# A change to a kernel

A Trainium2 kernel in raw Bass. Each change is traced through the code before it is run; then its result is given, and at the end why.

## The inputs

From the reference program:

~~~python
kernel_name = 'mk_vit_tower_postln_d4_tok_img256_r4_822c09'
~~~

The reference program's inputs, by name, type and shape:

~~~text
x: float32 [16, 3, 96, 96]
L0_tok_W: float32 [64, 768]
L0_tok_b: float32 [64]
L0_attn_ln_w: float32 [64]
L0_attn_ln_b: float32 [64]
L0_attn_Wu: float32 [64, 128]
L0_attn_bu: float32 [128]
L0_attn_Wv: float32 [64, 128]
L0_attn_bv: float32 [128]
L0_attn_Wbase: float32 [64, 128]
L0_attn_bbase: float32 [128]
L0_attn_q_w: float32 [1, 128]
L0_attn_q_b: float32 [1, 128]
L0_attn_k_w: float32 [1, 128]
L0_attn_k_b: float32 [1, 128]
L0_attn_w_rel: float32 [2047]
L0_attn_Wo: float32 [128, 64]
L0_attn_bo: float32 [64]
L0_ffn_gate_w: float32 [64, 8]
L0_ffn_gate_b: float32 [8]
L0_ffn_w1: float32 [8, 64, 256]
L0_ffn_b1: float32 [8, 256]
L0_ffn_w2: float32 [8, 256, 64]
L0_ffn_b2: float32 [8, 64]
L1_attn_nu_log: float32 [64]
L1_attn_theta_log: float32 [64]
L1_attn_gamma_log: float32 [64]
L1_attn_B_re: float32 [64, 64]
L1_attn_B_im: float32 [64, 64]
L1_attn_C_re: float32 [64, 64]
L1_attn_C_im: float32 [64, 64]
L1_ffn_router_w: float32 [8, 64]
L1_ffn_w1: float32 [8, 64, 64]
L1_ffn_b1: float32 [8, 64]
L1_ffn_w2: float32 [8, 64, 64]
L1_ffn_b2: float32 [8, 64]
L2_attn_Wq: float32 [64, 64]
L2_attn_Wk: float32 [64, 64]
L2_attn_Wv: float32 [64, 64]
L2_attn_Wo: float32 [64, 64]
L2_ffn_gamma: float32 [64]
L2_ffn_beta: float32 [64]
L2_ffn_Wr: float32 [64, 8]
L2_ffn_br: float32 [8]
L2_ffn_W1: float32 [8, 64, 128]
L2_ffn_b1: float32 [8, 128]
L2_ffn_W2: float32 [8, 128, 64]
L2_ffn_b2: float32 [8, 64]
L3_attn_W: float32 [64, 64]
L3_ffn_W1: float32 [64, 256]
L3_ffn_b1: float32 [256]
L3_ffn_Wg: float32 [256, 8]
L3_ffn_bg: float32 [8]
L3_ffn_Wd: float32 [8, 256, 64]
L3_ffn_bd: float32 [8, 64]
~~~

## The kernel

This version passes the check below. Parts that the changes do not touch are left out, as marked.

~~~python
from contextlib import ExitStack
import numpy as np
import concourse.bass as bass
from concourse import mybir
ALU = mybir.AluOpType
ACT = mybir.ActivationFunctionType
AX = mybir.AxisListType.X
F32 = mybir.dt.float32
BF16 = mybir.dt.bfloat16
I16, I32 = mybir.dt.int16, mybir.dt.int32
P = 128
IMAGES, SIDE, PATCH, CHANNELS = 16, 96, 16, 3
POS = (SIDE // PATCH) ** 2
TOK = IMAGES * POS
D = 64
HALF = TOK // 2
TT, NT = 96, HALF // 96
PER = IMAGES // 2
IN_K = CHANNELS * PATCH * PATCH // P
E = 8
CAP = -(-5 * TOK // (4 * E))
MPE = 1024
HEADS, DH, TOP = 4, 16, 8
SPAD = 40
QT = 5
LAST, HALF_KEYS = QT - 1, POS // 2
SCORE_UNITS = [(j, g) for j in (0, 1) for g in range(j + 1)] + [(LAST, s) for s in range(3)] \
    + [(j, g) for j in (2, 3) for g in range(j + 1)]
FT = 5
NEG = -1.0e30
EPS = 1e-5
FMAX = 3.4028234e38
PI = float(np.pi)
WIDTHS = [
# ... lines 35 to 48 left out
OFF = {}
# ... lines 50 to 53 left out
WCOLS = _at
GROUPS = {"tok": ("tok_w", "gamma_log"), "a0": ("bu", "bo_row"), "f0": ("gate_w", "w1_0"), "f0b": ("w2_0", "w2_0"),
          "cen": ("lru_c1", "b2_2"), "r1": ("lru_b1", "w1_1"), "r2": ("wq2", "w1_2"), "r3": ("W3", "Wd")}
CONST_WIDTHS = [("ident", P), ("ident2", P), ("centre", P), ("mean", 2), ("rope_c", POS), ("rope_s", POS), ("sign", 1),
                ("first", E), ("slot_id", E)]
COFF = {}
# ... lines 60 to 63 left out
CCOLS = _at
BCONST_WIDTHS = [("ones_tri", 2 * TT), ("ident", P), ("id2", D), ("selk", (QT + 1) * P), ("slot_base", 2 * NT * E)]
BOFF = {}
# ... lines 67 to 70 left out
BCOLS = _at
SEL1, SEL2 = 2 * E * P, E * P
SLOT_STEP = 1024
SAT = 3.3895313892515355e38
LIMIT_A = 2.0 ** -64
LIMIT_B = 0.5 * (1 + 2.0 ** -20) * 2.0 ** 64 / SAT
SEMS = """tok_w const bconst sels maskk patch0 patch1 patch2 patch3 patch4 patch5
w_a0 w_f0 w_f0b w_cen w_r1 w_r2 w_r3
zero3 rows_c wo_c cen_c wr_gam wr_bet_mm wr_bet rows_zero still topped replaced filled idrep
iota0 rows0 x0_t x0_ready slot slot_b slot_in disp x0_parts xd_done xd_in z0 h0_dve h0_act ys_done ys_in
put gate0 gate0_b gate0_in back
acc sq xc var sd rs bc hp xn
dve_step act_step pool_step
lru_exp lru_ang lru_sin lru_tab
proj_base proj_base_sw proj_v proj_u silu_base silu_v silu_u rope_tab rope_in q_ready k_ready qk_done kern_ready ctx_done uc_ready
logits exp_in exp_out onehot counted comb_split comb_turned comb_t ctf_ready gates z_done act_out gated y_done
guarded
lru_u lru_w
k_done q_done v2_done q_hi q_rest q_mid q_low q_parts k_parts k_bcast v2_ready score_mm score_red late_keys late_keys_in top_in top_out top_sum sub2 exp2_out norm2
prob2 prob2_t prob2_copied ctx2_done ctx2_ready
x3_done x3_ready s3_done h3_t h3_copied exp3_in exp3_out p3_ready p3_t p3_copied0 p3_copied1
h3_ready y3_done comb3_done wd_c logits3_T logits3_in bias3 bias3_c bias3_split hres hres_in tile3 ss
out_act out_dve stored""".split()
def tower(nc, patches, weights, consts, bconsts, sels, maskk, iota, rows0, bias3, scratch, out):
    with ExitStack() as ctx:
        def sb(name, shape, dt=F32):
            return ctx.enter_context(nc.sbuf_tensor(name, shape, dt))
        S = {n: ctx.enter_context(nc.semaphore(n)) for n in SEMS}
        X = sb("patch_sb", [P, IN_K, TOK])
        WT = sb("weights_sb", [P, WCOLS])
        CT = sb("consts_sb", [P, CCOLS])
        BT = sb("bconsts_sb", [P, BCOLS], BF16)
        SL = sb("selectors", [P, SEL1 + SEL2], BF16)
        def w(name, rows=P, r0=0):
            a, b = OFF[name]
            return WT[r0:r0 + rows, a:b]
        def c(name, rows=P, r0=0):
            a, b = COFF[name]
            return CT[r0:r0 + rows, a:b]
        def cb(name, rows=P, r0=0):
            a, b = BOFF[name]
            return BT[r0:r0 + rows, a:b]
        HP = sb("h", [P, HALF])
        XN = sb("xn", [P, HALF])
        XC = sb("centred", [P, HALF])
        SQ = sb("squares", [P, HALF])
        SD = sb("std", [P, 4 * NT])
        WRG, BRC = sb("router2_gamma", [P, 2 * E]), sb("router2_bias", [TT, E])
        RS = sb("rstd", [TT, 4 * NT])
# ... lines 120 to 123 left out
        V = sb("v_sb", [P, 8, P])
        RT = sb("rope_tables", [P, 4, POS])
        QP, QS, KP, KS = (sb(n, [P, TOK]) for n in ("qp", "qs", "kp", "ks"))
        QF, KF = sb("q_rot", [P, TOK]), sb("k_rot", [P, TOK])
        ST, KT = sb("s_biased", [P, 8, POS]), sb("kernel_T", [P, 8, POS])
        UC = sb("u_ctx", [P, TOK])
# ... lines 130 to 138 left out
        CTF = sb("combine_parts_T32", [P, HALF])
        idle_in = sb("idle_operand", [P, 512], BF16)
        RING, GRING = 8, 4
        HR = sb("hidden", [P, RING, 2, HALF])
        HG = sb("hidden_gated", [P, GRING, 2, HALF])
        DT = HR[0:CAP, :, :, :]
        SLOTS = E * CAP
        x_flat = X[:, :, :].rearrange("p k t -> p (k t)")
        x_bf = x_flat.bitcast(BF16)
        DS = [x_bf[0:TT, i * SLOTS:(i + 1) * SLOTS] for i in range(2 * NT)]
        in_x, n_x = NT * SLOTS, 2 * NT * D
        XR = x_flat[0:TT, in_x:in_x + n_x].rearrange("p (i d) -> p i d", d=D)
        XP = [x_bf[0:TT, 2 * (in_x + n_x) + j * n_x:2 * (in_x + n_x) + (j + 1) * n_x].rearrange("p (i d) -> p i d", d=D)
              for j in range(3)]
        IO = sb("slot_iota", [TT, SLOTS], I16)
        BR0 = sb("bias0_row", [P, E * D])
        XK = sb("x0_tok", [TT, 2 * NT, D])
        slot = sb("slot_of_token", [TT, 2 * NT])
        SLB = KP[:, :].rearrange("p (h n) -> p h n", h=2)
        XD = sb("x0_slots", [P, SLOTS // 2])
        HD = [[x[:, 0:4 * CAP] for x in pair] for pair in ((U, B1), (B2, UC))]
        YP, YN = (x[0:CAP, 0:E * D].rearrange("p (s f) -> p s f", s=2) for x in (KS, QP))
        YS = QF[0:CAP, 0:E * D].rearrange("p (e d) -> p e d", d=D)
        PB = QS[:, 0:HALF]
        RY, RX = sb("guard_y", [P, HALF]), sb("limits_y", [P, HALF])
# ... lines 164 to 170 left out
        ua, ub = sb("lru_ua", [P, TOK]), sb("lru_ub", [P, TOK])
        wst = sb("lru_state", [P, TOK])
        WC, WS = sb("lru_wc", [P, TOK]), sb("lru_ws", [P, TOK])
        QA = sb("q_parts12", [P, QT * P], BF16)
        QB = sb("q_part3_sel", [P, (QT + 1) * P], BF16)
        q2b = sb("q2_tmp", [D, QT * P], BF16)
        qres = sb("q_rest", [P, QT * P])
        KB = sb("k_parts_img", [P, POS * D], BF16)
        k1f = sb("k_rest", [TT, NT * P])
        kp3 = sb("k_parts_tok", [TT, 3, NT * P], BF16)
        SC = sb("scores", [P, QT, HEADS, SPAD])
        REP = sb("scores_rest", [P, QT, HEADS, SPAD])
        PR = sb("probs", [P, QT, HEADS, 64])
        top = sb("top8", [P, QT, HEADS, 8])
        X1 = X[:, :, :].rearrange("p k t -> p (k t)")
        SE = X1[:, 0:QT * HEADS * SPAD].rearrange("p (j h s) -> p j h s", j=QT, h=HEADS)
        TE = X1[:, QT * HEADS * SPAD:QT * HEADS * (SPAD + 8)].rearrange("p (j h s) -> p j h s", j=QT, h=HEADS)
        CUT = ((0, 3, 24), (3, QT, SPAD))
        d20 = [sb(f"row_stat{i}", [P, QT * HEADS]) for i in range(2)]
        PT = sb("probs_T", [P, 2, QT * P])
        VB = sb("v_blockdiag", [P, 2, IMAGES, 2 * DH])
        CX = sb("ctx2_sb", [P, HALF])
        XT = sb("x3_T", [P, HALF])
# ... lines 194 to 196 left out
        ET = sb("probs3_T", [POS, 8, P])
        HB = sb("h_by_image", [POS, PER, P])
        HH = HR[:, 0:2, :, :].rearrange("p c h n -> p c (h n)")
        BR = sb("bias3_rows", [65, E * D])
# ... lines 201 to 203 left out
        YM = X[:, :, :].rearrange("p k t -> p (k t)")[:, 0:FT * (E + 1) * D].rearrange("p (i d e) -> p i d e", e=E + 1, d=D)
        def pieces3(q):
            return ((0, D // 2), (D // 2, D)) if q >= FT - 2 else ((0, D),)
        def y3(q, a, b):
            bank = (4, 0, 1, 2, 3)[q] if a == 0 else {FT - 2: G + 1, FT - 1: MB}[q]
            return PS[0:64 if q == 0 else P, bank, 0:(b - a) * E]
        LT = sb("logits3_T", [P, P + 64])
        R = sb("residual", [P, FT, D])
        R2, ss = sb("residual_sq", [P, FT, D]), sb("square_sums", [P, FT])
        O = sb("out_sb", [P, FT, D])
        warm = sb("table_warm", [1, 32])
        PS = ctx.enter_context(nc.psum_tensor("ps", [P, 8, 512], F32))
        ZA, ZB, G, YB, MB = 0, 2, 4, 6, 7
        def two(bank, rows=P, r0=0):
            return PS[r0:r0 + rows, bank:bank + 2, 0:HALF]
        def flat2(bank, n, rows=P):
            return PS[0:rows, bank:bank + 2, :].rearrange("p b f -> p (b f)")[:, 0:n]
        def halves(ap):
            return ap.rearrange("p (h n) -> p h n", h=2)
# ... lines 223 to 228 left out
        psCT = PS[0:8 * E, MB, 128:128 + HALF // 2].bitcast(BF16)
        def cols(t):
            return slice(t * TT, (t + 1) * TT)
        psQ = PS[:, ZB:ZB + 2, 0:320].rearrange("p h (j r) -> p h j r", j=QT)
        def slots(x):
            return x[:, :].rearrange("p (j h r) -> p h j r", j=QT, h=2)
        def key_rows(engine, part, h):
            at = 64 + part * IMAGES + h * PER
            engine.dma_start(KB[at:at + PER, :], kp3[:, part, h * NT * D:(h + 1) * NT * D]).then_inc(S["k_bcast"], 16)
        def strips(x):
            return x.rearrange("p (n t) -> p t n", t=NT)
        def in_strips(x):
            return x.rearrange("p (t n) -> p t n", t=NT)
        def rows(h):
            return slice(h * 64, h * 64 + 64)
        def img(b):
            return (b % 2) * 64, b // 2
        FFN = {1: E // 2, 2: E}
        BASE = {1: 0, 2: E // 2}
        CHUNKS = E // 2 + E
        GATE_AT = {1: [G, ZA, ZB, G], 2: [G, ZA, G, ZB, ZA, G, ZB, ZA]}
        def staged(x):
            return x.rearrange("p (g s f) -> p s g f", g=2, s=2)
# ... lines 252 to 254 left out
        def bias0(s, g, j):
            at = 2 * (4 * g + 2 * s) + j
            return w("b1_0")[:, at:at + 1]
        def token_ids():
            return SLB[0:CAP, :, :].rearrange("p h n -> p (h n)")
        def put_rows(engine, e):
            return engine.tensor_scalar(DT[:, e, :, :].rearrange("p h n -> p (h n)"), token_ids(),
                                        c("slot_id", CAP)[:, e:e + 1], None, ALU.is_equal)
# ... lines 263 to 265 left out
            def load(group, sem):
                a, b = OFF[GROUPS[group][0]][0], OFF[GROUPS[group][1]][1]
                sp.dma_start(WT[:, a:b], weights[:, a:b]).then_inc(S[sem], 16)
# ... lines 269 to 305 left out
        def _(pool):
            steps = [0]
            def link(ins):
                steps[0] += 1
                ins.then_inc(S["pool_step"], 1)
                pool.wait_ge(S["pool_step"], steps[0])
            def split_tokens():
                for h in range(2):
                    at = slice(h * NT, (h + 1) * NT)
                    pool.wait_ge(S["x0_ready"], (h + 1) * NT)
                    link(pool.tensor_copy(XP[0][:, at, :], XK[:, at, :]))
                    link(pool.tensor_tensor(XR[:, at, :], XK[:, at, :], XP[0][:, at, :], ALU.subtract))
                    link(pool.tensor_copy(XP[1][:, at, :], XR[:, at, :]))
                    pool.tensor_tensor(XP[2][:, at, :], XR[:, at, :], XP[1][:, at, :], ALU.subtract)\
                        .then_inc(S["x0_parts"], 1)
            def gates32(n):
                pool.wait_ge(S["comb_t"], n)
                pool.tensor_copy(CTF[0:8 * E, :], CT3[0:8 * E, :]).then_inc(S["ctf_ready"], 1)
# ... lines 324 to 356 left out
                n = min(known, POS - 1 - known)
                cz, sz = ck[:, known:known + 1], sk[:, known:known + 1]
                cj, sj = ck[:, 1:n + 1], sk[:, 1:n + 1]
                new = slice(known + 1, known + n + 1)
                link(pool.tensor_scalar(tt1[:, 0:n], sj, sz, None, ALU.mult))
                link(pool.tensor_scalar(tt2[:, 0:n], sj, cz, None, ALU.mult))
                link(pool.tensor_scalar(ck[:, new], cj, cz, None, ALU.mult))
                link(pool.tensor_scalar(sk[:, new], cj, sz, None, ALU.mult))
                link(pool.tensor_tensor(ck[:, new], ck[:, new], tt1[:, 0:n], ALU.subtract))
                link(pool.tensor_tensor(sk[:, new], sk[:, new], tt2[:, 0:n], ALU.add))
                known += n
            pool.tensor_scalar(Cin[:, :], ck[:, :], par[:, 3:4], None, ALU.mult).then_inc(S["lru_tab"], 1)
            pool.tensor_scalar(Sin[:, :], sk[:, :], par[:, 3:4], c("sign"), ALU.mult, ALU.mult).then_inc(S["lru_tab"], 1)
            pool.tensor_scalar(Cout[:, :], ck[:, :], c("sign"), None, ALU.mult).then_inc(S["lru_tab"], 1)
            pool.tensor_scalar(Sout[:, :], sk[:, :], -1.0, None, ALU.mult).then_inc(S["lru_tab"], 1)
            gates32(1)
            pool.wait_ge(S["bconst"], 16)
            pool.tensor_copy(KB[0:64, :].rearrange("p (s e) -> p s e", s=POS),
                             cb("id2", 64).unsqueeze(1).to_broadcast([64, POS, D])).then_inc(S["idrep"], 1)
            pool.wait_ge(S["idrep"], 1)
            pool.tensor_copy(QB[64:120, :], cb("selk", 56, 64)).then_inc(S["idrep"], 1)
            pool.wait_ge(S["idrep"], 2)
            pool.wait_ge(S["w_r2"], 16)
            pool.tensor_scalar(WRG[:, :], w("Wr"), w("gam2"), None, ALU.mult).then_inc(S["wr_gam"], 1)
            for a, b, keys in CUT:
                pool.wait_ge(S["topped"], b * HEADS)
                pool.tensor_tensor(SE[:, a:b, :, 0:keys].rearrange("p j h s -> p (j h) s"),
                                   SC[:, a:b, :, 0:keys].rearrange("p j h s -> p (j h) s"),
                                   top[:, a:b, :, 0].rearrange("p j h -> p (j h)").unsqueeze(2)
                                   .to_broadcast([P, (b - a) * HEADS, keys]), ALU.subtract).then_inc(S["sub2"], 1)
            pool.wait_ge(S["top_sum"], 1)
# ... lines 388 to 403 left out
        def _(pe):
            mm = pe.matmul
            def idle(n, bank):
                for _ in range(n):
                    mm(PS[:, bank, :], idle_in[:, 0:P], idle_in[:, :], start=True, stop=True)
            def variance(k):
                idle(2, ZA)
                pe.wait_ge(S["sq"], k + 1)
                for t in range(NT):
                    last = mm(psVar[:, 2 * t:2 * t + 2], SQ[:, cols(t)], c("mean"),
                              start=True, stop=True)
                last.then_inc(S["var"], 1)
            def broadcast(dst, at):
                for t in range(NT):
                    for h in range(2):
                        last = mm(dst[rows(h), cols(t)], RS[:, at + 2 * t + h:at + 2 * t + h + 1].to_broadcast([TT, D]),
                                  c("ident", TT)[:, 0:TT], start=True, stop=True)
                last.then_inc(S["bc"], 1)
            def spread(k):
                bank = {1: ZB, 4: MB}.get(k, ZA)
                idle(0 if k in (1, 3, 4) else 3, bank)
                pe.wait_ge(S["rs"], k + 1)
                broadcast(psBC, 0)
                idle(1 if k == 1 else 2, bank)
            def residual(name, stop=False):
                mm(psY, c(name), HP[:, :], start=True, stop=stop, skip_group_check=True)
            def logits(n, src, weight):
                for t in range(NT):
                    last = mm(PS[0:TT, MB, 2 * E * t:2 * E * (t + 1)], src[:, cols(t)], weight, start=True, stop=True)
                last.then_inc(S["logits"], 1)
            def ffn(n, src):
# ... lines 435 to 438 left out
                def up(ch):
                    z = ZA if ch % 2 == 0 else ZB
                    if ch >= 2:
                        pe.wait_ge(S["act_out"], BASE[n] + ch - 1)
                    for h in range(2):
                        last = mm(PS[:, z + h, 0:HALF], w1[rows(h), ch, :], src[rows(h), :], start=True, stop=True)
                    last.then_inc(S["z_done"], 1)
                def gate(g, bank, after=None):
                    if after is not None:
                        pe.wait_ge(S["gated"], BASE[n] + after + 1)
                    for h in range(2):
                        last = mm(PS[:, bank + h, 0:HALF], sel[:, g, h, :], CT3[:, :], start=True, stop=True)
                    last.then_inc(S["gates"], 1)
                def down(ch):
                    pe.wait_ge(S["gated"], BASE[n] + ch + 1)
                    for h in range(2):
                        last = mm(PS[rows(h), YB, 0:HALF], w2[:, ch, :], HG[:, ch % GRING, h, :],
                                  start=False, stop=(ch == chunks - 1), skip_group_check=True)
                    last.then_inc(S["y_done"], 1)
                def bias2(start):
                    pe.wait_ge(S["ctf_ready"], n)
                    mm(psY, w(f"b2_{n}"), CTF[:, :], start=start, stop=False, skip_group_check=True)
# ... lines 461 to 484 left out
                else:
                    gate(0, G)
                    up(6)
                    up(7)
                    pe.wait_ge(S["hp"], 6)
                    residual("ident")
                    pe.wait_ge(S["act_out"], BASE[2] + 7)
# ... lines 492 to 506 left out
            def before_down(s):
                mm(psS[s].rearrange("p (g f) -> p g f", g=2), ones[:, 0:CAP], staged(BR0[:, :])[:, s],
                   start=True, stop=False, skip_group_check=True)
            def experts0():
# ... lines 511 to 513 left out
                def dispatch(i):
                    pe.wait_ge(S["disp"], i + 1)
                    for j in range(3):
                        for g in range(2):
                            last = mm(psD[rows(g), :], XP[j][:, i, :], DS[i][:, g * slots:(g + 1) * slots],
                                      start=(i == j == 0), stop=(i == 2 * NT - 1 and j == 2), skip_group_check=True)
                    return last
                def up(s):
                    pe.wait_ge(S["xd_in"], s + 1)
                    for r in range(2):
                        for ch in range(2):
                            for g in range(2):
                                j = 2 * r + ch
                                last = mm(PS[:, 2 * s + g, j * CAP:(j + 1) * CAP], w1[rows(g), 2 * s + r, ch, :],
                                          XD[rows(g), (2 * s + r) * CAP:(2 * s + r + 1) * CAP],
                                          start=True, stop=True)
                    last.then_inc(S["z0"], 1)
                def down(s):
                    for r in range(2):
                        for g in range(2):
                            e = 4 * g + 2 * s + r
                            pe.wait_ge(S["h0_act" if g == 0 else "h0_dve"], 4 * s + 2 * r + 2)
                            for ch in range(2):
                                last = mm(psS[s][:, (2 * g + r) * D:(2 * g + r + 1) * D], HD[s][g][:, (2 * r + ch) * CAP:(2 * r + ch + 1) * CAP], w2[:, e, ch, :],
                                          start=False, stop=(ch == 1), skip_group_check=True)
                    last.then_inc(S["ys_done"], 1)
                def bring_back(s):
                    pe.wait_ge(S["ys_in"], s + 1)
                    for g in range(2):
                        for r in range(2):
                            e = 4 * g + 2 * s + r
                            pe.wait_ge(S["put"], 4 * s + 2 * g + r + 1)
                            for h in range(2):
                                last = mm(psBack[rows(h), :], YS[:, e, :], DT[:, e, h, :],
                                          start=(s == g == r == 0), stop=(s == g == r == 1), skip_group_check=True)
                    return last
# ... lines 550 to 560 left out
                last.then_inc(S["counted"], 1)
                pe.wait_ge(S["hp"], 2)
                before_down(1)
                idle(1, ZB)
# ... lines 565 to 640 left out
            pe.wait_ge(S["silu_u"], 1)
            pe.wait_ge(S["hp"], 1)
            residual("ident")
            pe.wait_ge(S["wo_c"], 1)
            mm(psY, w("bo_row"), ones[:, :], start=False, stop=False, skip_group_check=True)
# ... lines 646 to 651 left out
            last.then_inc(S["ctx_done"], 1)
            idle(4, MB)
            pe.wait_ge(S["uc_ready"], 1)
            for h in range(2):
# ... lines 656 to 658 left out
            variance(1)
            pe.wait_ge(S["xc"], 2)
            pe.wait_ge(S["w_f0"], 16)
            logits(0, XC, w("gate_w"))
            pe.wait_ge(S["rows0"], 16)
            before_down(0)
            idle(1, ZB)
            for t in range(NT):
                last = pe.transpose(PS[0:TT, ZA, t * P:(t + 1) * P], XC[:, cols(t)], c("ident"))
            last.then_inc(S["x0_t"], 1)
            spread(1)
            experts0()
            residual("ident")
            idle(2, ZA)
            pe.wait_ge(S["guarded"], 1)
            mm(psY, c("centre"), RY[:, :], start=False, stop=True, skip_group_check=True).then_inc(S["acc"], 1)
            variance(2)
            spread(2)
            pe.wait_ge(S["w_r1"], 16)
            pe.wait_ge(S["hp"], 3)
            for bank, name in ((ZA, "lru_b1"), (ZB, "lru_b2")):
                for h in range(2):
                    last = mm(PS[:, bank + h, 0:HALF], w(name)[rows(h), :], HP[rows(h), :], start=True, stop=True)
                last.then_inc(S["lru_u"], 1)
            pe.wait_ge(S["cen_c"], 1)
            residual("ident")
            idle(9, MB)
            for which, (name, src) in enumerate((("lru_c1", WC), ("lru_c2", WS))):
                pe.wait_ge(S["lru_w"], which + 1)
                for h in range(2):
                    last = mm(PS[rows(h), YB, 0:HALF], w(name), src[:, h * HALF:(h + 1) * HALF],
                              start=False, stop=(which == 1), skip_group_check=True)
            last.then_inc(S["acc"], 1)
            variance(3)
            pe.wait_ge(S["xc"], 4)
            logits(1, XC, w("router_w"))
            spread(3)
            pe.wait_ge(S["hp"], 4)
            ffn(1, HP)
            variance(4)
            pe.wait_ge(S["w_r2"], 16)
            pe.wait_ge(S["xc"], 5)
            for t in range(NT):
                last = mm(PS[0:TT, ZA, t * P:(t + 1) * P], XC[:, cols(t)], w("wk"), start=True, stop=True)
            last.then_inc(S["k_done"], 1)
            spread(4)
            pe.wait_ge(S["hp"], 5)
            for h in range(2):
                last = mm(PS[:, ZB + h, 0:HALF], w("wq2")[rows(h), :],
                          HP[rows(h), :].rearrange("p (b n) -> p n b", n=POS), start=True, stop=True)
                last = mm(PS[:, ZB + h, HALF:320], w("wq2")[rows(h), :],
                          HP[rows(h), :].rearrange("p (b n) -> p n b", n=POS)[:, 8 * LAST:POS], start=True, stop=True)
            last.then_inc(S["q_done"], 1)
            for b8 in range(PER):
                for hp in range(2):
                    for h in range(2):
                        last = mm(PS[hp * 64:hp * 64 + POS, G + h, b8 * 32:(b8 + 1) * 32],
                                  HP[rows(h), b8 * POS:(b8 + 1) * POS],
                                  w("wv2")[rows(h), hp * 32:(hp + 1) * 32], start=True, stop=True)
            last.then_inc(S["v2_done"], 1)
            residual("ident")
# ... lines 720 to 788 left out
            pe.wait_ge(S["wr_gam"], 1)
            pe.wait_ge(S["xc"], 6)
            logits(2, XC, WRG[:, :])
            idle(1, ZA)
            pe.wait_ge(S["rs"], 6)
            broadcast(psBC2, 2 * NT)
            broadcast(psY, 0)
# ... lines 796 to 800 left out
            pe.wait_ge(S["w_r3"], 16)
            pe.wait_ge(S["hp"], 7)
            mm(PS[:, ZB, 0:HALF], w("W3"), HP[:, :], start=True, stop=True).then_inc(S["x3_done"], 1)
            for b8 in range(PER):
                last = pe.transpose(PS[0:POS, G + b8 // 4, (b8 % 4) * P:(b8 % 4 + 1) * P],
# ... lines 806 to 833 left out
            spread(7)
            pe.wait_ge(S["hp"], 8)
            w13 = w("w1_3").rearrange("p (c f) -> p c f", c=2)
            for ch in range(2):
# ... lines 838 to 841 left out
            def n3(q):
                return 64 if q == 0 else P
            def tok3(q, ch):
                return HH[:, ch, 4 * P:TOK] if q == 0 else HH[:, ch, (q - 1) * P:q * P]
# ... lines 846 to 853 left out
            def bias(q, a=0, b=D):
                mm(y3(q, a, b), one3[:, 0:n3(q)], BD3[:, a * E:b * E], start=True, stop=False, skip_group_check=True)
            def part(q, ch, a=0, b=D):
                return mm(y3(q, a, b), tok3(q, ch), wd[:, ch, a * E:b * E], start=False, stop=(ch == 1),
                          skip_group_check=True)
            def logits_T(ch):
                for q in range(1, FT):
                    mm(PS[32 * (q - 1):32 * (q - 1) + E, MB, 0:P], w("Wg")[:, ch * E:(ch + 1) * E], tok3(q, ch),
                       start=False, stop=(ch == 1), skip_group_check=True)
                return mm(PS[0:E, MB, P:P + 64], w("Wg")[:, ch * E:(ch + 1) * E], tok3(0, ch),
                          start=False, stop=(ch == 1), skip_group_check=True)
# ... lines 865 to 886 left out
        def _(act):
            steps = [0]
            def link(ins):
                steps[0] += 1
                ins.then_inc(S["act_step"], 1)
                act.wait_ge(S["act_step"], steps[0])
            def square(k, sem, count):
                act.wait_ge(S[sem], count)
                if k == 4:
                    act.activation(in_strips(SQ[:, :]), strips(psY), ACT.Square).then_inc(S["sq"], 1)
                else:
                    act.activation(SQ[:, :], psY, ACT.Square).then_inc(S["sq"], 1)
                act.wait_ge(S["var"], k + 1)
                if k == 5:
                    act.activation(SD[0:TT, 2 * NT:4 * NT], psVar, ACT.Sqrt, bias=eps[0:TT, 1:2], scale=1.0 + EPS)\
                       .then_inc(S["sd"], 1)
                act.activation(SD[0:TT, 0:2 * NT], psVar, ACT.Sqrt, bias=eps[0:TT, 0:1]).then_inc(S["sd"], 1)
            tables = [0]
            def table(func):
                tables[0] += 1
                act.activation(warm[:, tables[0]:tables[0] + 1], warm[:, 0:1], func)
            def hidden(n, func, chunk):
                for ch in chunk:
                    at = BASE[n] + ch
                    act.wait_ge(S["z_done"], at + 1)
                    if at >= RING:
                        act.wait_ge(S["gated"], at - RING + 1)
                    act.activation(HR[:, at % RING, :, :], two(ZA if ch % 2 == 0 else ZB), func,
                                   bias=w(f"b1_{n}")[:, ch:ch + 1]).then_inc(S["act_out"], 1)
# ... lines 916 to 928 left out
            act.wait_ge(S["proj_base"], 1)
            act.activation(halves(B1[:, :]), two(ZA), ACT.Silu, bias=w("bbase")).then_inc(S["silu_base"], 1)
            act.wait_ge(S["proj_base_sw"], 1)
            act.activation(halves(B2[:, :]), two(G), ACT.Silu, bias=w("bbase_sw")).then_inc(S["silu_base"], 1)
            act.wait_ge(S["silu_base"], 2)
            for dst, src, nm_ in ((QP, B1, "q_%s"), (QS, B2, "q_%s_sw")):
# ... lines 935 to 939 left out
            act.wait_ge(S["proj_u"], 1)
            act.activation(halves(U[:, :]), two(YB), ACT.Silu, bias=w("bu")).then_inc(S["silu_u"], 1)
            table(ACT.Sqrt)
            square(1, "acc", 2)
            act.wait_ge(S["x0_t"], 1)
            act.wait_ge(S["rs"], 2)
            for h in range(2):
                for t in range(NT):
                    act.activation(XK[:, h * NT + t, :], PS[0:TT, ZA, t * P + h * D:t * P + (h + 1) * D], ACT.Copy,
                                   scale=RS[:, 2 * t + h:2 * t + h + 1]).then_inc(S["x0_ready"], 1)
            table(ACT.Exp)
            act.wait_ge(S["exp_in"], 1)
            act.activation(ex[0:TT, :, :], t8[0][0:TT, :, :], ACT.Exp).then_inc(S["exp_out"], 1)
            act.wait_ge(S["slot_b"], 1)
            act.activation(SLB[:, :, :], two(ZB), ACT.Copy).then_inc(S["slot_in"], 1)
            table(ACT.Sqrt)
            act.wait_ge(S["xd_done"], 1)
            for s in range(2):
                act.activation(XD[:, 2 * s * CAP:2 * (s + 1) * CAP], psD[:, 2 * s * CAP:2 * (s + 1) * CAP], ACT.Copy)\
                   .then_inc(S["xd_in"], 1)
            for s in range(2):
                act.wait_ge(S["z0"], s + 1)
                for j in range(4):
                    act.activation(HD[s][0][:, j * CAP:(j + 1) * CAP], PS[:, 2 * s, j * CAP:(j + 1) * CAP], ACT.Relu,
                                   bias=bias0(s, 0, j)).then_inc(S["h0_act"], 1)
            act.wait_ge(S["gate0_b"], 1)
            act.activation(PB[:, :], psPB, ACT.Copy).then_inc(S["gate0_in"], 1)
            square(2, "acc", 3)
            square(3, "acc", 4)
            table(ACT.Gelu)
            act.wait_ge(S["w_r1"], 16)
            act.wait_ge(S["exp_in"], 2)
            act.activation(m6[2][0:TT, :], m6[1][0:TT, :], ACT.Tanh, scale=0.5).then_inc(S["exp_out"], 1)
            hidden(1, ACT.Gelu, range(E // 2))
            table(ACT.Sqrt)
            square(4, "y_done", BASE[2])
            table(ACT.Exp)
            for part in range(3):
                act.wait_ge(S["k_parts"], part + 1)
                key_rows(act, part, 1)
            act.wait_ge(S["q_rest"], 1)
            act.activation(q2b[:, :], qres[0:64, :], ACT.Copy).then_inc(S["q_mid"], 1)
            act.activation(QA[64:128, :], qres[64:128, :], ACT.Copy).then_inc(S["q_low"], 1)
            act.wait_ge(S["v2_done"], 1)
            for hp in range(2):
                for h in range(2):
                    act.activation(VB[hp * 64:hp * 64 + POS, :, h * PER:(h + 1) * PER, hp * DH:(hp + 1) * DH],
                                   PS[hp * 64:hp * 64 + POS, G + h, 0:256].rearrange("p (b a d) -> p a b d", a=2, d=DH),
                                   ACT.Copy).then_inc(S["v2_ready"], 1)
            act.wait_ge(S["late_keys"], 1)
            act.activation(SC[0:96, LAST, :, HALF_KEYS:POS],
                           PS[0:96, MB, 0:HEADS * HALF_KEYS].rearrange("p (h s) -> p h s", h=HEADS), ACT.Copy)\
               .then_inc(S["late_keys_in"], 1)
            act.wait_ge(S["top_in"], 1)
# ... lines 994 to 998 left out
            act.wait_ge(S["prob2_t"], 2)
            act.activation(PT[:, 1, :], flat2(ZB, QT * P), ACT.Copy).then_inc(S["prob2_copied"], 1)
            act.wait_ge(S["ctx2_done"], 1)
            act.activation(CX[:, :].rearrange("p (b n) -> p b n", n=POS),
                           PS[:, MB, 0:PER * SPAD].rearrange("p (b n) -> p b n", n=SPAD)[:, :, 0:POS],
                           ACT.Copy).then_inc(S["ctx2_ready"], 1)
            square(5, "acc", 5)
            table(ACT.Gelu)
# ... lines 1007 to 1014 left out
            act.wait_ge(S["x3_done"], 1)
            act.activation(XT[:, :], PS[:, ZB, 0:HALF], ACT.Copy).then_inc(S["x3_ready"], 1)
            act.wait_ge(S["h3_t"], 1)
            act.activation(HB[:, :, :].rearrange("p b d -> p (b d)"), flat2(G, PER * P, POS), ACT.Copy)\
# ... lines 1019 to 1035 left out
            act.wait_ge(S["logits3_T"], 1)
            act.activation(LT[:, :], PS[:, MB, 0:P + 64], ACT.Copy).then_inc(S["logits3_in"], 1)
            table(ACT.Exp)
            act.wait_ge(S["exp_in"], 4)
            act.activation(ex[:, 0:FT, :], t8[0][:, 0:FT, :], ACT.Exp).then_inc(S["exp_out"], 1)
            act.wait_ge(S["hres"], 1)
            act.activation(YM[0:64, 0, :, E], PS[0:64, YB, 0:D], ACT.Copy).then_inc(S["hres_in"], 1)
            act.activation(YM[:, 1:FT, :, E].rearrange("p (h b) d -> p h b d", b=2),
                           PS[:, YB, D:D + 2 * P].rearrange("p (b h d) -> p h b d", b=2, h=2), ACT.Copy)\
               .then_inc(S["hres_in"], 1)
            table(ACT.Sqrt)
            def squares3(q):
                p = 64 if q == 0 else P
                act.wait_ge(S["tile3"], q + 1)
                act.activation(R2[0:p, q, :], R[0:p, q, :], ACT.Square, accum_out=ss[0:p, q:q + 1]).then_inc(S["ss"], 1)
            def root3(a, b):
                act.wait_ge(S["ss"], b)
                act.activation(SD[:, a:b], ss[:, a:b], ACT.Sqrt, bias=eps[:, 0:1], scale=1.0 / D).then_inc(S["sd"], 1)
            def out3(q):
                p = 64 if q == 0 else P
                act.activation(O[0:p, q, :], R[0:p, q, :], ACT.Copy, scale=m6[5][0:p, q:q + 1]).then_inc(S["out_act"], 1)
            for q in range(3):
                squares3(q)
            root3(0, 3)
            squares3(3)
            root3(3, 4)
            act.wait_ge(S["rs"], 9)
            for q in range(3):
                out3(q)
            act.wait_ge(S["rs"], 10)
            out3(3)
            squares3(4)
            root3(4, FT)
        @block.vector
        def _(dve):
            steps = [0]
            def step(ins):
                steps[0] += 1
                ins.then_inc(S["dve_step"], 1)
            def sync():
                dve.wait_ge(S["dve_step"], steps[0])
            def link(ins):
                step(ins)
                sync()
            def centre_rows(a, parts, groups, sem):
                x = WT[0:parts, a:a + groups * D].rearrange("p (g d) -> p g d", d=D)
                link(dve.tensor_reduce(csum[0:parts, 0:groups], x, AX, ALU.add))
                sums = csum[0:parts, 0:groups].unsqueeze(2).to_broadcast([parts, groups, D])
                dve.scalar_tensor_tensor(x, sums, -1.0 / D, x, ALU.mult, ALU.add).then_inc(S[sem], 1)
            def variance(k):
                dve.wait_ge(S["sq"], k + 1)
                if k == 4:
                    dve.tensor_copy(in_strips(XC[:, :]), strips(psY)).then_inc(S["xc"], 1)
                else:
                    dve.tensor_copy(XC[:, :], psY).then_inc(S["xc"], 1)
                dve.wait_ge(S["sd"], k + 1 if k < 5 else k + 2)
                n = 4 * NT if k == 5 else 2 * NT
                dve.reciprocal(RS[:, 0:n], SD[0:TT, 0:n]).then_inc(S["rs"], 1)
            def normalise(k, dst, sem, spread=psBC):
                dve.wait_ge(S["bc"], k + 1 if k < 5 else k + 2)
                dve.tensor_tensor(dst, XC[:, :], spread, ALU.mult).then_inc(S[sem], 1)
            def col(x, p, n):
                return x[0:p, 0:n].unsqueeze(2).to_broadcast([p, n, E])
            def t_(x, p, n):
                return x[0:p, 0:n, :]
            def top_first(dst, score, best, tmp, mxi, p, n):
                link(dve.tensor_tensor(t_(tmp, p, n), t_(score, p, n), col(best, p, n), ALU.is_equal))
                link(dve.tensor_tensor(t_(tmp, p, n), t_(tmp, p, n),
                                       c("first", p).unsqueeze(1).to_broadcast([p, n, E]), ALU.mult))
                link(dve.tensor_reduce(mxi[0:p, 0:n], t_(tmp, p, n), AX, ALU.max))
                if dst is not None:
                    link(dve.tensor_tensor(t_(dst, p, n), t_(tmp, p, n), col(mxi, p, n), ALU.is_equal))
            def turned_gates(n):
                dve.wait_ge(S["comb_turned"], n)
                dve.tensor_copy(CT3[0:8 * E, :], psCT).then_inc(S["comb_t"], 1)
                if n == 2:
                    normalise(5, HP[:, :], "hp", psY)
# ... lines 1113 to 1124 left out
                def mark(i):
                    step(dve.match_replace(kept[0:p, i, :], best[0:p, i, :], lg[0:p, i, :], 3 * NEG))
# ... lines 1127 to 1149 left out
            def gate_hidden(n):
                for ch in range(FFN[n]):
                    at = BASE[n] + ch
                    dve.wait_ge(S["act_out"], at + 1)
                    if at >= GRING:
                        dve.wait_ge(S["y_done"], at - GRING + 1)
                    dve.wait_ge(S["gates"], at + 1)
                    dve.tensor_tensor(HG[:, at % GRING, :, :], HR[:, at % RING, :, :], two(GATE_AT[n][ch]), ALU.mult)\
                       .then_inc(S["gated"], 1)
# ... lines 1159 to 1170 left out
            variance(0)
            dve.wait_ge(S["xc"], 1)
            step(dve.tensor_copy(HP[:, :], XC[:, :]))
            normalise(0, QF[:, 0:HALF], "hp")
            dve.wait_ge(S["hp"], 1)
            dve.tensor_scalar(XN[:, :], QF[:, 0:HALF], w("ln_w"), w("ln_b"), ALU.mult, ALU.add).then_inc(S["xn"], 1)
            dve.wait_ge(S["w_a0"], 16)
# ... lines 1178 to 1183 left out
            def imgs(x):
                return x[:, :].rearrange("p (b n) -> p b n", b=IMAGES)
            def parity(x):
                return x[:, :].rearrange("p (q a n) -> p a q n", a=2, n=POS)
            def each_image(table):
                return table.unsqueeze(1).to_broadcast([P, IMAGES, POS])
# ... lines 1190 to 1193 left out
            link(dve.tensor_tensor(imgs(KS), imgs(B2), each_image(RT[:, 1, :]), ALU.mult))
            dve.tensor_tensor(KF[:, :], KP[:, :], KS[:, :], ALU.add).then_inc(S["k_ready"], 1)
            dve.wait_ge(S["rope_in"], 1)
            dve.tensor_tensor(imgs(QP), imgs(QP), tab_c, ALU.mult).then_inc(S["q_ready"], 1)
# ... lines 1198 to 1217 left out
            def router(n, scaled):
                p, k = TT, 2 * NT
                dve.wait_ge(S["logits"], n + 1)
                if scaled is not None:
                    dve.wait_ge(S["rs"], scaled + 1)
                    link(dve.tensor_tensor(lg[0:p, :, :], psL, col(RS, p, k), ALU.mult))
                if n == 0:
# ... lines 1225 to 1231 left out
            def in_order(x):
                return x.rearrange("p (h t) e -> p h t e", h=2)
            def by_tile(x):
                return x.rearrange("p (t h) e -> p h t e", h=2)
            def experts0():
                k = 2 * NT
                count = t8[1][0:TT, :, :]
                dve.wait_ge(S["counted"], 1)
                link(dve.tensor_tensor(count, psN, ohb[:, :, :], ALU.mult))
                dve.tensor_reduce(slot[:, :], count, AX, ALU.add).then_inc(S["slot"], 1)
                dve.wait_ge(S["slot"], 1)
                dve.wait_ge(S["iota0"], 16)
                for i in range(2 * NT):
                    dve.tensor_scalar(DS[i], IO[:, :], slot[:, i:i + 1], None, ALU.is_equal).then_inc(S["disp"], 1)
                dve.wait_ge(S["exp_out"], 1)
                link(dve.tensor_reduce(m6[2][0:TT, :], ex[0:TT, :, :], AX, ALU.add))
                dve.reciprocal(m6[3][0:TT, :], m6[2][0:TT, :]).then_inc(S["gate0"], 1)
                dve.wait_ge(S["slot_in"], 1)
                def put(s):
                    for g in range(2):
                        for r in range(2):
                            put_rows(dve, 4 * g + 2 * s + r).then_inc(S["put"], 1)
                def relu(s):
                    dve.wait_ge(S["z0"], s + 1)
                    for j in range(4):
                        dve.tensor_scalar(HD[s][1][:, j * CAP:(j + 1) * CAP], PS[:, 2 * s + 1, j * CAP:(j + 1) * CAP],
                                          bias0(s, 1, j), 0.0, ALU.add, ALU.max).then_inc(S["h0_dve"], 1)
                def finite(s):
                    dve.wait_ge(S["ys_done"], s + 1)
                    step(dve.tensor_scalar(YP[:, s, :], psS[s], 0.0, SAT, ALU.max, ALU.min))
                    step(dve.tensor_scalar(YN[:, s, :], psS[s], 0.0, -SAT, ALU.min, ALU.max))
                    sync()
                    dve.tensor_tensor(staged(YS[:, :, :].rearrange("p e d -> p (e d)"))[:, s], YP[:, s, :].rearrange("p (g f) -> p g f", g=2),
                                      YN[:, s, :].rearrange("p (g f) -> p g f", g=2),
                                      ALU.add).then_inc(S["ys_in"], 1)
                put(0)
                put(1)
                relu(0)
                relu(1)
                finite(0)
                finite(1)
                dve.wait_ge(S["gate0_in"], 1)
                dve.wait_ge(S["back"], 1)
                step(dve.tensor_tensor(RY[:, :], psBack, PB[:, :], ALU.mult))
                step(dve.tensor_scalar(nf[:, :], psBack, LIMIT_A, LIMIT_B, ALU.mult, ALU.mult))
                sync()
                link(dve.tensor_scalar(RX[:, :], nf[:, :], 1.0e4, None, ALU.mult))
                dve.copy_predicated(RY[:, :], nf[:, :], RX[:, :]).then_inc(S["guarded"], 1)
            variance(1)
            router(0, 1)
            link(dve.tensor_reduce(m6[0][0:TT, :], lg[0:TT, :, :], AX, ALU.max))
            top_first(None, lg, m6[0], t8[1], m6[1], TT, 2 * NT)
            dve.tensor_tensor(in_order(ohb[:, :, :]), by_tile(t8[1][0:TT, :, :]), by_tile(col(m6[1], TT, 2 * NT)), ALU.is_equal)\
               .then_inc(S["onehot"], 1)
            dve.tensor_tensor(t8[0][0:TT, :, :], lg[0:TT, :, :], col(m6[0], TT, 2 * NT), ALU.subtract)\
               .then_inc(S["exp_in"], 1)
            normalise(1, HP[:, :], "hp")
            experts0()
            variance(2)
            normalise(2, HP[:, :], "hp")
            dve.wait_ge(S["lru_tab"], 4)
            def by_image(ap):
                return ap[:, :].rearrange("p (h b n) -> p h b n", h=2, b=8)
            def over_images(tab):
                return tab[:, :].unsqueeze(1).unsqueeze(1).to_broadcast([P, 2, 8, POS])
            dve.wait_ge(S["lru_u"], 1)
            step(dve.tensor_tensor(by_image(ua), two(ZA).rearrange("p h (b n) -> p h b n", b=8), over_images(Cin), ALU.mult))
            dve.wait_ge(S["lru_u"], 2)
            link(dve.tensor_tensor(by_image(ub), two(ZB).rearrange("p h (b n) -> p h b n", b=8), over_images(Sin), ALU.mult))
            link(dve.tensor_tensor(ua[:, :], ua[:, :], ub[:, :], ALU.add))
            link(dve.tensor_tensor_scan(wst[:, :], rr[:, :], ua[:, :], 0.0, ALU.mult, ALU.add))
            dve.tensor_tensor(by_image(WC), by_image(wst), over_images(Cout), ALU.mult).then_inc(S["lru_w"], 1)
            dve.tensor_tensor(by_image(WS), by_image(wst), over_images(Sout), ALU.mult).then_inc(S["lru_w"], 1)
            variance(3)
            router(1, 3)
            normalise(3, HP[:, :], "hp")
            top2(1)
            gate_hidden(1)
            variance(4)
            dve.wait_ge(S["k_done"], 1)
            dve.wait_ge(S["rs"], 5)
            psK = PS[0:TT, ZA, 0:NT * P].rearrange("p (t h e) -> p h t e", t=NT, h=2)
            def by_half(x):
                return x.rearrange("p (h t e) -> p h t e", h=2, t=NT)
            link(dve.tensor_tensor(by_half(k1f[:, :]), psK, RS[:, 0:2 * NT].rearrange("p (t h) -> p h t", h=2)
                                   .unsqueeze(3).to_broadcast([TT, 2, NT, D]), ALU.mult))
            dve.tensor_copy(kp3[:, 0, :], k1f[:, :]).then_inc(S["k_parts"], 1)
            dve.wait_ge(S["bc"], 5)
            dve.tensor_tensor(strips(HP[:, :]), in_strips(XC[:, :]), in_strips(psBC), ALU.mult).then_inc(S["hp"], 1)
            dve.wait_ge(S["k_parts"], 1)
            link(dve.tensor_tensor(k1f[:, :], k1f[:, :], kp3[:, 0, :], ALU.subtract))
# ... lines 1323 to 1331 left out
            dve.wait_ge(S["wr_bet_mm"], 1)
            dve.tensor_tensor(BRC[:, :], PS[0:TT, MB, 0:E], w("br", TT), ALU.add).then_inc(S["wr_bet"], 1)
            for n, (j, g) in enumerate(SCORE_UNITS):
                keys = min(8, HALF_KEYS - 8 * g) if j == LAST else 8
# ... lines 1336 to 1374 left out
            variance(5)
            dve.wait_ge(S["bc"], 6)
            link(dve.tensor_tensor(XN[:, :], XC[:, :], psBC2, ALU.mult))
            dve.tensor_scalar(XN[:, :], XN[:, :], w("gam2"), w("bet2"), ALU.mult, ALU.add).then_inc(S["xn"], 1)
# ... lines 1379 to 1388 left out
            def s3(h):
                return PS[:, ZA + h, 0:4 * POS].rearrange("p (q m) -> p q m", q=4)
            def half3(x, h):
                return x[:, 4 * h:4 * h + 4]
            def row3(x, h):
                return half3(x, h).unsqueeze(2).to_broadcast([P, 4, POS])
# ... lines 1395 to 1407 left out
            def centre_wd(ch):
                dve.scalar_tensor_tensor(wd[:, ch], wd_sums[:, ch].unsqueeze(1).to_broadcast([P, D, E]), -1.0 / D,
                                         wd[:, ch], ALU.mult, ALU.add).then_inc(S["wd_c"], 1)
# ... lines 1411 to 1429 left out
            def rows3(q):
                return 64 if q == 0 else P
            def gated3(q, a, b):
                p = rows3(q)
                step(dve.tensor_tensor(YM[0:p, q, a:b, 0:E],
                                       y3(q, a, b).rearrange("p (d e) -> p d e", e=E),
                                       comb[0:p, q, :].unsqueeze(1).to_broadcast([p, b - a, E]), ALU.mult))
            def summed3(q, a, b):
                p = rows3(q)
                dve.wait_ge(S["hres_in"], 1 if q == 0 else 2)
                sync()
                ins = dve.tensor_reduce(R[0:p, q, a:b], YM[0:p, q, a:b, :], AX, ALU.add)
                if b == D:
                    ins.then_inc(S["tile3"], 1)
                else:
                    step(ins)
            def rstd3(n, a, b):
                dve.wait_ge(S["sd"], 10 + n)
                dve.reciprocal(m6[5][:, a:b], SD[:, a:b]).then_inc(S["rs"], 1)
            done = 0
            for q in range(FT):
# ... lines 1451 to 1459 left out
            rstd3(2, 4, FT)
            dve.wait_ge(S["rs"], 11)
            dve.tensor_scalar(O[:, FT - 1, :], R[:, FT - 1, :], m6[5][:, FT - 1:FT], None, ALU.mult)\
               .then_inc(S["out_dve"], 1)
def _constants():
    cst = np.zeros((P, CCOLS), np.float32)
    bcs = np.zeros((P, BCOLS), np.float32)
    def put(dst, off, name, a, r0=0):
        s, e = off[name]
        dst[r0:r0 + a.shape[0], s:e] = a.reshape(a.shape[0], -1)
# ... lines 1470 to 1480 left out
    put(cst, COFF, "first", np.tile(E - np.arange(E), (P, 1)))
# ... lines 1482 to 1485 left out
    put(bcs, BOFF, "slot_base", np.tile(SLOT_STEP * np.arange(E), 2 * NT).reshape(1, -1))
# ... lines 1487 to 1494 left out
    put(bcs, BOFF, "selk", np.tile(hit, (3, 1)).astype(np.float32), 64)
# ... lines 1496 to 1507 left out
def _pack(i):
    pk = np.zeros((P, WCOLS), np.float32)
    def put(name, a, r0=0):
        s, e = OFF[name]
        pk[r0:r0 + a.shape[0], s:e] = a.reshape(a.shape[0], -1)
    def col(name, a):
        put(name, a.reshape(-1, 1))
    def both(name, a):
        put(name, a)
        put(name, a, 64)
    def diag(name, a):
        r, n = a.shape
        s, e = OFF[name]
        pk[0:r, s:s + n] = a
        pk[r:2 * r, s + n:e] = a
    def over(name, a):
        put(name, np.tile(a.reshape(1, -1), (P, 1)))
    def swap(a):
        return np.concatenate([a[..., 64:], a[..., :64]], -1)
    put("tok_w", i["L0_tok_W"].T.reshape(IN_K, P, D).transpose(1, 0, 2))
    put("tok_b_row", np.tile(i["L0_tok_b"], 2).reshape(1, -1))
# ... lines 1529 to 1547 left out
    put("bo_row", np.tile(i["L0_attn_bo"], 2).reshape(1, -1))
    def parts(name, b2):
        diag(name, np.tile(b2, (4, 1)))
# ... lines 1551 to 1587 left out
def kernel(**inputs):
# ... lines 1589 to 1594 left out
    arrays = {
# ... lines 1596 to 1601 left out
        "iota": np.tile((SLOT_STEP * np.arange(E)[:, None] + np.arange(CAP)[None, :] + 1).reshape(1, -1), (TT, 1))
        .astype(np.int16),
        "rows0": i["L0_ffn_b2"].reshape(1, -1),
        "bias3": np.tile(i["L3_ffn_bd"].T.reshape(1, -1), (3, 1)).astype(np.float32),
    }
    nc = bacc.Bacc("TRN2", target_bir_lowering=False, num_devices=1)
    args = [nc.dram_tensor(n, a.shape, mybir.dt.from_np(a.dtype), kind="ExternalInput").ap()
            for n, a in arrays.items()]
    scratch = nc.dram_tensor("k_scratch", (3, TOK, D), BF16, kind="Internal").ap()
    out = nc.dram_tensor("out_0", (TOK, D), F32, kind="ExternalOutput").ap()
# ... lines 1612 to 1615 left out
~~~

## The check

Each version is built for the chip and then run in the instruction-level simulator with its race detector on. The run must end, and the outputs must be finite and agree with the reference within bounds. A version can fail by a data race, a semaphore race, a deadlock, NaN or inf, wrong values, a read of memory that it has not written, or a refusal by the build. The simulator fills memory that was never written with NaN and refuses most reads of bytes that still belong to an earlier tile.

## Change 1, to the kernel above

~~~diff
--- before.py
+++ after.py
@@ -85,7 +85,7 @@
 proj_base proj_base_sw proj_v proj_u silu_base silu_v silu_u rope_tab rope_in q_ready k_ready qk_done kern_ready ctx_done uc_ready
 logits exp_in exp_out onehot counted comb_split comb_turned comb_t ctf_ready gates z_done act_out gated y_done
 guarded
-lru_u lru_w
+lru_u lru_w rstd_lru
 k_done q_done v2_done q_hi q_rest q_mid q_low q_parts k_parts k_bcast v2_ready score_mm score_red late_keys late_keys_in top_in top_out top_sum sub2 exp2_out norm2
 prob2 prob2_t prob2_copied ctx2_done ctx2_ready
 x3_done x3_ready s3_done h3_t h3_copied exp3_in exp3_out p3_ready p3_t p3_copied0 p3_copied1
@@ -369,6 +369,9 @@
             pool.tensor_scalar(Sin[:, :], sk[:, :], par[:, 3:4], c("sign"), ALU.mult, ALU.mult).then_inc(S["lru_tab"], 1)
             pool.tensor_scalar(Cout[:, :], ck[:, :], c("sign"), None, ALU.mult).then_inc(S["lru_tab"], 1)
             pool.tensor_scalar(Sout[:, :], sk[:, :], -1.0, None, ALU.mult).then_inc(S["lru_tab"], 1)
+            pool.wait_ge(S["xc"], 3)
+            pool.wait_ge(S["rstd_lru"], 2)
+            pool.tensor_tensor(HP[:, :], XC[:, :], KS[:, 0:HALF], ALU.mult).then_inc(S["hp"], 1)
             gates32(1)
             pool.wait_ge(S["bconst"], 16)
             pool.tensor_copy(KB[0:64, :].rearrange("p (s e) -> p s e", s=POS),
@@ -673,16 +676,23 @@
             pe.wait_ge(S["guarded"], 1)
             mm(psY, c("centre"), RY[:, :], start=False, stop=True, skip_group_check=True).then_inc(S["acc"], 1)
             variance(2)
-            spread(2)
             pe.wait_ge(S["w_r1"], 16)
-            pe.wait_ge(S["hp"], 3)
+            pe.wait_ge(S["xc"], 3)
             for bank, name in ((ZA, "lru_b1"), (ZB, "lru_b2")):
                 for h in range(2):
-                    last = mm(PS[:, bank + h, 0:HALF], w(name)[rows(h), :], HP[rows(h), :], start=True, stop=True)
+                    last = mm(PS[:, bank + h, 0:HALF], w(name)[rows(h), :], XC[rows(h), :], start=True, stop=True)
                 last.then_inc(S["lru_u"], 1)
+            pe.wait_ge(S["rs"], 3)
+            for h in range(2):
+                for t in range(NT):
+                    last = mm(PS[:, G + h, cols(t)], RS[:, 2 * t + h:2 * t + h + 1].to_broadcast([TT, P]),
+                              c("ident", TT)[:, 0:TT], start=True, stop=True)
+            last.then_inc(S["bc"], 1)
             pe.wait_ge(S["cen_c"], 1)
+            idle(6, MB)
+            pe.wait_ge(S["hp"], 3)
             residual("ident")
-            idle(9, MB)
+            idle(4, MB)
             for which, (name, src) in enumerate((("lru_c1", WC), ("lru_c2", WS))):
                 pe.wait_ge(S["lru_w"], which + 1)
                 for h in range(2):
@@ -965,6 +975,9 @@
             act.wait_ge(S["gate0_b"], 1)
             act.activation(PB[:, :], psPB, ACT.Copy).then_inc(S["gate0_in"], 1)
             square(2, "acc", 3)
+            act.wait_ge(S["bc"], 3)
+            for h in range(2):
+                act.activation(KS[rows(h), 0:HALF], PS[rows(h), G + h, 0:HALF], ACT.Copy).then_inc(S["rstd_lru"], 1)
             square(3, "acc", 4)
             table(ACT.Gelu)
             act.wait_ge(S["w_r1"], 16)
@@ -1288,7 +1301,6 @@
             normalise(1, HP[:, :], "hp")
             experts0()
             variance(2)
-            normalise(2, HP[:, :], "hp")
             dve.wait_ge(S["lru_tab"], 4)
             def by_image(ap):
                 return ap[:, :].rearrange("p (h b n) -> p h b n", h=2, b=8)
@@ -1299,6 +1311,9 @@
             dve.wait_ge(S["lru_u"], 2)
             link(dve.tensor_tensor(by_image(ub), two(ZB).rearrange("p h (b n) -> p h b n", b=8), over_images(Sin), ALU.mult))
             link(dve.tensor_tensor(ua[:, :], ua[:, :], ub[:, :], ALU.add))
+            dve.wait_ge(S["bc"], 3)
+            link(dve.tensor_tensor(ua[:, :].rearrange("p (h n) -> p h n", h=2), ua[:, :].rearrange("p (h n) -> p h n", h=2),
+                                   two(G), ALU.mult))
             link(dve.tensor_tensor_scan(wst[:, :], rr[:, :], ua[:, :], 0.0, ALU.mult, ALU.add))
             dve.tensor_tensor(by_image(WC), by_image(wst), over_images(Cout), ALU.mult).then_inc(S["lru_w"], 1)
             dve.tensor_tensor(by_image(WS), by_image(wst), over_images(Sout), ALU.mult).then_inc(S["lru_w"], 1)
~~~

### Trace

1. The hunks, in order.
 - SEMS gains `rstd_lru`.
 - Pool, after the four `lru_tab` increments: waits `xc` 3 and `rstd_lru` 2, then HP = XC * KS[:, 0:HALF], `hp` +1.
 - PE: `spread(2)` goes. The LRU matmuls read XC after `xc` 3. Six matmuls broadcast RS into banks G and G+1 (4, 5), `bc` +1. `idle` on MB is split 6/4 around the `hp` 3 wait and the residual.
 - ACT, after `square(2)`: waits `bc` 3 and copies PS rows(h), bank G+h, into KS, `rstd_lru` +1 twice.
 - DVE: `normalise(2)` goes. After ua + ub it waits `bc` 3 and multiplies ua by `two(G)`.

2. Semaphore space. The SEMS list holds about 154 names, and one more stays below the 256 on the core that the Trainium skill gives, of which some are reserved. KS already exists, so SBUF does not grow.

3. Values. Before, u = W.T(XC * rstd). The factor is constant over the contracted rows of one half h, so it can move behind the matmul. The broadcast computes out[m, n] = RS[n, 2t+h] through the 96x96 identity, for all 128 output rows. Trips are h=0,t=0: column 0 to bank 4, cols 0:96; h=0,t=2: column 4, cols 192:288; h=1,t=2: column 5, bank 5. ua is laid out as (h b n), so (h n) with n=288 matches `two(G)`. For HP, KS rows 0:64 come from bank 4 and rows 64:128 from bank 5, the per-half value that `broadcast` used to give. The arithmetic agrees.

4. Does `hp` still count correctly? Increments 1 and 2 come from `normalise(0)` and `normalise(1)`; the third is now Pool's. Pool waits `xc` 3, which follows `acc` 3, which PE issues after its `hp` 2 wait. The fourth, `normalise(3)`, waits `bc` 4, which PE raises in `spread(3)` after its `hp` 3 wait. No foreign increment can meet `hp` 3. Closed.

5. Does `bc` still count? It is 2 after `spread(1)`, 3 after the new block, 4 after `spread(3)`. The wait in `normalise(3)` is `k + 1` = 4. Closed.

6. Is HP overwritten while read? The last reader of the old HP is `residual("ident")` after `experts0()`, before `acc` 3. Pool's write follows `xc` 3, which follows `sq` 3 and `acc` 3. The new HP is read by PE after `hp` 3. Closed by `pool.wait_ge(S["xc"], 3)`.

7. Is XC rewritten too early? `variance(3)` on DVE waits `sq` 4, behind `acc` 4, behind PE's `hp` 3 wait and the LRU matmuls on the same in-order engine. Both Pool's and PE's reads end before it. Closed.

8. KS. Its columns also serve as YP, which DVE writes and reads in `finite`. Those reads end before `ys_in` 2, hence before `guarded`, `acc` 3 and `bc` 3. Pool reads KS after `rstd_lru` 2, both increments from ACT. Aliases in left-out lines cannot be checked. The operands are SBUF for Pool, and one PSUM input for DVE's multiply; both are legal.

9. Does any chain close into a cycle? Pool needs ACT's copies, which need `bc` 3, which needs PE with `xc` 3 and `rs` 3. Both come from DVE's `variance(2)`, which needs nothing from this Pool instruction. PE then waits `hp` 3, while DVE proceeds through `lru_u` and `bc` 3. Pool's later work, `gates32(1)`, `idrep` and `wr_gam`, serves later stages. No cycle.

10. LRU matmuls into ZA and ZB no longer wait for `rs` 3. Could ACT still be reading psVar there? psVar's bank is in a left-out line. After `variance(1)` the kernel writes MB, bank ZB and bank ZA before any `rs` wait, which speaks against those banks; ZB+1 is undecided. This gives no finding.

11. Writes into G and G+1. Earlier psPB and psBack readers are finished by `guarded`, since DVE waits `gate0_in` first. A psVar there would be read before `rs` 3. Later PE writers follow `lru_w` 2, behind DVE's read, and `hp` 3, behind ACT's reads. PE against either reader is ordered.

12. ACT against DVE on G and G+1. ACT runs:
 `act.wait_ge(S["bc"], 3)` then reads `PS[rows(h), G + h, 0:HALF]`.
 DVE runs:
 `dve.wait_ge(S["bc"], 3)` then reads `two(G)`.
 Is there an edge between these reads? ACT raises only `rstd_lru`, awaited by Pool alone. Pool raises `hp`, awaited by PE. Before DVE's multiply, DVE waits only `lru_tab` 4, `lru_u` 1 and 2, `bc` 3 and its own `dve_step`; none follows ACT's copies. In reverse, ACT waits on nothing that follows DVE's multiply. The pair is unordered on bank 4, quadrants 0 and 1, and on bank 5, quadrants 2 and 3.

13. Both are reads, so does it matter? The Trainium skill on PSUM says that two engines touching one bank and quadrant together raise a collision, ScalarE read with VectorE read included, and that colliding readers mostly get wrong data. The kernel elsewhere orders such pairs: `variance` makes DVE wait `sq` before reading psY, which ACT's Square also reads, and the expert ReLUs use banks 2s and 2s+1. The new pair has no such edge.

14. Would they overlap in time? DVE has up to three 576-element operations near `bc` 3, while ACT has two 288-element copies of roughly 0.4 us each. ACT probably ends first, but only by timing, and `square(2)` or a slow start could shift it. A detector based on ordering would report it; one based only on actual overlap might not.

15. Weighing. Values, counts, HP, XC and KS close. The one fault is the unordered ACT and DVE access to banks G and G+1 after `bc` 3, a PSUM bank conflict. The expected result is a data race report there; the remaining doubt is whether two reads with a likely time gap are reported.

Verdict before the run: it fails with a data race (chance of passing: 27 in 100).

### Result

The version failed with a data race.

~~~text
PsumBankConflict: PSUM bank conflict (core 0): DVE READ(ps) and the earlier Activation READ(ps) both use PSUM bank 4, partitions 0-31, and nothing orders them: the earlier instruction is Activation instruction #43 and engine DVE is only synchronized with Activation instructions through #42.
Prior Instruction I-1228 : ACT Activation wait:S[bc]>=3 out=[dt.float32@ks_set:[[576, 64], [1, 288]]] in=[dt.float32@ps_set+2048:[[4096, 64], [1, 288]], 0, 1, 0] func=ActivationFunctionType.Copy  update:S[rstd_lru]++1
Current Instruction I-1515 : DVE TensorTensor wait:S[bc]>=3 out=[dt.float32@lru_ua_set:[[576, 128], [1, 576]]] in=[dt.float32@lru_ua_set:[[576, 128], [1, 576]], dt.float32@ps_set+2048:[[4096, 128], [512, 2], [1, 288]]] op=AluOpType.mult  update:S[dve_step]++1
~~~

## Trying a fix

Step 12 found it: I-1228 is ACT's h=0 copy from bank 4, I-1515 DVE's `two(G)` multiply, and DVE is synchronized only through Activation #42, not #43. DVE must also await `rstd_lru` 2, covering the bank 5 copy that the message does not name.

~~~diff
--- before.py
+++ after.py
@@ -1313,4 +1313,5 @@
             link(dve.tensor_tensor(ua[:, :], ua[:, :], ub[:, :], ALU.add))
             dve.wait_ge(S["bc"], 3)
+            dve.wait_ge(S["rstd_lru"], 2)
             link(dve.tensor_tensor(ua[:, :].rearrange("p (h n) -> p h n", h=2), ua[:, :].rearrange("p (h n) -> p h n", h=2),
                                    two(G), ALU.mult))
~~~

`rstd_lru` reaches 2 only after both ACT copies, so neither bank 4 nor bank 5 is shared any longer. No cycle arises: the copies need `square(2)` and `bc` 3, both independent of this multiply. No semaphore or memory is added. The run got past the LRU matmuls, so step 10's doubt about psVar looks settled. What remains is a hidden fault later, around Pool's HP write or an alias of KS in left-out lines. Chance of passing: 88 in 100.

The patched version passed the check.

The run confirms that DVE's added wait orders the multiply after both ACT copies and the check found no second fault; the patched version was not run on a chip. This cures the fault. The kept `bc` 3 wait is now implied by `rstd_lru` 2. Making ACT wait for DVE's read would be another place to mend.

## Why change 1 failed

The rule comes from the Trainium skill's PSUM page: accesses by two engines to one bank and 32-partition quadrant must be ordered, reads against reads included. Before the change, the printed lines gave the third broadcast one reader, `normalise(2)` on DVE.

On a chip the same page measured ScalarE-read with VectorE-read collisions as an error with mostly wrong data for the readers. Harm follows if the two reads overlap in time; whether they do here is not run.

The trace in hindsight. Steps 12 and 13 decided it and hold: the first found the missing edge, the second cited the right rule for two reads. The result settles the doubt of step 15: two reads are reported for missing order, whatever the likely time gap that step 14 estimated. Step 10 left psVar's bank open and step 8 left KS aliases open because of omitted lines; the patched version keeps those parts of the change and passes the check. Step 10 names only ZB+1 as undecided, but the LRU matmuls also write ZA+1, whose use the printed lines leave just as open. The timing in step 14 is an estimate, not run. Its remark that `square(2)` could shift the order of the reads is false: `bc` 3 follows `rs` 3, which follows `sd` 3, the last increment of `square(2)`, so `square(2)` has ended before either engine passes its `bc` 3 wait.

To carry over. When a change lets two engines access one PSUM bank in the same 32-partition quadrant, at the same bytes or at others, check for an order between the two accesses themselves as well as after the producer, even if both only read. A shared wait on the producer's semaphore leaves them unordered in the same bank and quadrant.
